# A change to a kernel

A Trainium2 kernel in raw Bass. Each change is traced through the code before it is run; then its result is given, and at the end why.

## The inputs

The reference program's inputs, by name, type and shape:

~~~text
x: float32 [4, 256, 256]
ctx_1024: float32 [4, 256, 128]
L0_attn_weight_qkv: float32 [768, 256]
L0_attn_weight_out: float32 [256, 256]
L0_xattn_in_proj_w: float32 [256, 128]
L0_xattn_conv_w: float32 [256, 4]
L0_xattn_conv_b: float32 [256]
L0_xattn_x_proj_w: float32 [40, 256]
L0_xattn_dt_proj_w: float32 [256, 8]
L0_xattn_dt_proj_b: float32 [256]
L0_xattn_A_log: float32 [256, 16]
L0_xattn_D: float32 [256]
L0_ffn_w_gate: float32 [1024, 256]
L0_ffn_w_up: float32 [1024, 256]
L0_ffn_w_down: float32 [256, 1024]
~~~

## The kernel

This version passes the check below. Parts that the changes do not touch are left out, as marked.

~~~python
import concourse.bass as bass
from concourse import mybir
from contextlib import ExitStack
ALU = mybir.AluOpType
ACT = mybir.ActivationFunctionType
AX = mybir.AxisListType
F32 = mybir.dt.float32
BF16 = mybir.dt.bfloat16
P = 128
L, N, E = 4, 256, 256
H, DH = 16, 16
B, S, DM = 4, 256, 128
DI, DS, DC, DR = 256, 16, 4, 8
FI = 1024
T = L * N
NT = T // P
HALF = DI // P
BT = B * S
BANK = 512
ATT_SCALE = DH ** -0.5
LN_EPS = 1e-5
Q_EPS = 1e-5
MAGIC = 1.5 * 2.0 ** 23
MASKED = -1e30
NPAR = DC + 3 + DS
BC = 2 * DS
PARTS = 3
def build(nc, xt, x, wqkv, wo, ctxt, inp, par, xproj, dtproj, wgate, wup, wdown, out):
    with ExitStack() as ctx:
        def sb(name, shape, dt=F32):
            return ctx.enter_context(nc.sbuf_tensor(name, shape, dt))
        def psum(name, shape, dt=F32):
            return ctx.enter_context(nc.psum_tensor(name, shape, dt))
        def sem(name):
            return ctx.enter_context(nc.semaphore(name))
        ident = sb("ident", [P, P])
        ident_bf = sb("ident_bf", [P, P], BF16)
        ones = sb("ones", [P, P])
# ... lines 39 to 45 left out
        xt_sb = sb("xt_sb", [P, 2, T])
        wqkv_sb = sb("wqkv_sb", [P, 2, 3 * E])
        wo_sb = sb("wo_sb", [P, 2, E])
        ctx_sb = sb("ctx_sb", [DM, BT])
        inp_sb = sb("inp_sb", [DM, DI])
        par_sb = sb("par_sb", [P, HALF, NPAR])
        xproj_sb = sb("xproj_sb", [P, HALF, PARTS * BC + DR])
        dtproj_sb = sb("dtproj_sb", [DR, DI])
        wraw = sb("wraw", [P, 3, 2048])
        wq = sb("wq", [P, 3, 2048], BF16)
        qkv = sb("qkv", [P, NT, 3 * E])
        sc = sb("sc", [P, L, L, 2 * H])
        mx = sb("mx", [P, L, 2 * H])
        den = sb("den", [P, L, 2 * H])
        ot_sb = sb("ot_sb", [P, 2, T])
        x1 = sb("x1", [P, NT, E])
        u = sb("u", [P, HALF, BT])
        delta = sb("delta", [P, HALF, BT])
        a_neg = sb("a_neg", [P, HALF, DS])
        dt_lo = sb("dt_lo", [DR, BT])
        mid = sb("mid", [PARTS * BC, BT], BF16)
        bc3 = sb("bc3", [PARTS * BC, BT], BF16)
# ... lines 68 to 76 left out
        wsum = sb("wsum", [P, 3])
        wscale = sb("wscale", [P, 3])
        thr = sb("thr", [P, 3])
        nthr = sb("nthr", [P, 3])
# ... lines 81 to 90 left out
        oscale = sb("oscale", [P, NT])
        prod = [a[:].rearrange("p k (l w) -> p (k l) w", l=2) for a in (state, cs)]
        o_sb = y[:].rearrange("p h (l w) -> p (h l) w", l=2)
        du = xt_sb
        rest = ctx_sb[0:PARTS * BC, :]
        conv = delta
        soft = y
# ... lines 98 to 109 left out
        p_y = psum("p_y", [P, 2 * BANK])
        p_b = [psum("p_b0", [P, 2 * BANK]), psum("p_b1", [P, 2 * BANK])]
        p_c = psum("p_c", [P, 2 * BANK])
        s_ctx, s_par, s_proj, s_xt, s_wqkv, s_x, s_wo = map(sem, ["s_ctx", "s_par", "s_proj", "s_xt", "s_wqkv", "s_x", "s_wo"])
        s_wraw = [sem(f"s_wraw{i}") for i in range(3)]
        s_out = [sem("s_out0"), sem("s_out1")]
        s_const = sem("s_const")
# ... lines 117 to 119 left out
        s_act = sem("s_act")
        s_pool = sem("s_pool")
        s_xin = sem("s_xin")
        s_conv = sem("s_conv")
        s_u = sem("s_u")
        s_qkv = sem("s_qkv")
        s_qkv_sb = sem("s_qkv_sb")
        s_xdbl = sem("s_xdbl")
        s_dtlo = sem("s_dtlo")
        s_high = sem("s_high")
        s_bc = sem("s_bc")
        s_dt0 = sem("s_dt0")
        s_dt1 = sem("s_dt1")
        s_soft = sem("s_soft")
        s_wabs = sem("s_wabs")
        s_x2 = sem("s_x2")
        s_gscale = sem("s_gscale")
        s_wscale = sem("s_wscale")
# ... lines 138 to 140 left out
        s_wtot = sem("s_wtot")
        s_wq = sem("s_wq")
        s_qk = sem("s_qk")
        s_qkr = sem("s_qkr")
        s_sub = sem("s_sub")
        s_exp = sem("s_exp")
        s_prob = sem("s_prob")
        s_pv = sem("s_pv")
        s_du = sem("s_du")
        s_brep, s_crep, s_dbu, s_decay, s_scan, s_csb, s_cs, s_sum = map(
            sem, ["s_brep", "s_crep", "s_dbu", "s_decay", "s_scan", "s_csb", "s_cs", "s_sum"])
        s_zero = sem("s_zero")
        s_y = sem("s_y")
        s_ddiag = sem("s_ddiag")
        s_ot = sem("s_ot")
        s_ot_sb = sem("s_ot_sb")
# ... lines 157 to 172 left out
        block = ctx.enter_context(nc.Block())
        def cols(c):
            return slice(c * BANK, (c + 1) * BANK)
        @block.sync
        def _(sp):
            sp.dma_start(ctx_sb[:], ctxt).then_inc(s_ctx, 16)
            sp.dma_start(inp_sb[:], inp).then_inc(s_ctx, 16)
            sp.dma_start(par_sb[:], par).then_inc(s_par, 16)
            sp.dma_start(xt_sb[:], xt).then_inc(s_xt, 16)
            sp.dma_start(wqkv_sb[:], wqkv).then_inc(s_wqkv, 16)
            sp.dma_start(xproj_sb[:], xproj).then_inc(s_proj, 16)
            sp.dma_start(dtproj_sb[:], dtproj).then_inc(s_proj, 16)
            for i, w in enumerate((wgate, wup, wdown)):
                sp.dma_start(wraw[:, i, :], w).then_inc(s_wraw[i], 16)
            sp.dma_start(wo_sb[:], wo).then_inc(s_wo, 16)
            sp.dma_start(x_sb[:], x).then_inc(s_x, 16)
            with sp.Fori(0, NT // 2) as pair:
                for k in range(2):
                    t = pair * 2 + k
                    sp.wait_ge(s_fin, t + 1)
                    sp.dma_start(out[:, bass.ds(t, 1), :], fin[:, k:k + 1, 0:E]).then_inc(s_out[k], 16)
            for k in range(2):
                sp.wait_ge(s_out[k], 16 * NT // 2)
        @block.tensor
        def _(pe):
            pe.wait_ge(s_ctx, 32)
            for h in range(HALF):
                for c in range(2):
                    mm = pe.matmul((p_y, p_b[0])[h][:, cols(c)], inp_sb[:, h * P:(h + 1) * P], ctx_sb[:, cols(c)],
                                   start=True, stop=True)
                mm.then_inc(s_xin, 1)
            def qkv_tile(t):
                if t >= 2:
                    pe.wait_ge(s_qkv_sb, t - 1)
                for lo, hi in ((0, BANK), (BANK, 3 * E)):
                    for e in range(2):
                        mm = pe.matmul((p_b[1], p_c)[t % 2][:, lo:hi], xt_sb[:, e, t * P:(t + 1) * P],
                                       wqkv_sb[:, e, lo:hi], start=(e == 0), stop=(e == 1))
                mm.then_inc(s_qkv, 1)
            pe.wait_ge(s_xt, 16)
            pe.wait_ge(s_wqkv, 16)
            for t in range(4):
                qkv_tile(t)
            pe.wait_ge(s_proj, 32)
            pe.wait_ge(s_u, 2)
            for dst, lo, hi in ((p_b[0], PARTS * BC, PARTS * BC + DR), (p_y, 0, PARTS * BC)):
                for c in range(2):
                    for h in range(HALF):
                        mm = pe.matmul(dst[0:hi - lo, cols(c)], xproj_sb[:, h, lo:hi], u[:, h, cols(c)],
                                       start=(h == 0), stop=(h == 1))
                mm.then_inc(s_xdbl, 1)
            for t in range(4, 6):
                qkv_tile(t)
            pe.wait_ge(s_dtlo, 1)
            for h in range(HALF):
                if h == 1:
                    pe.wait_ge(s_bc, 1)
                for c in range(2):
                    mm = pe.matmul((p_b[0], p_y)[h][:, cols(c)], dtproj_sb[:, h * P:(h + 1) * P], dt_lo[:, cols(c)],
                                   start=True, stop=True)
                mm.then_inc((s_dt0, s_dt1)[h], 1)
            for t in range(6, NT):
                qkv_tile(t)
            pe.wait_ge(s_const, 4)
            pe.wait_ge(s_wabs, 3)
            pe.wait_ge(s_qkv_sb, NT)
            pe.matmul(p_c[:, 0:3], ones[:], wsum[:], start=True, stop=True).then_inc(s_wtot, 1)
            pe.wait_ge(s_wscale, 1)
            pe.wait_ge(s_du, 1)
            for g in range(2):
                pe.wait_ge(s_pv, g + 1)
                for tt in range(4):
                    for e in range(2):
                        t = g * 4 + tt
                        mm = pe.transpose((p_c, p_b[0])[g][:, e * BANK + tt * P:e * BANK + (tt + 1) * P],
                                          o_sb[:, t // 2, (t % 2) * E + e * P:(t % 2) * E + (e + 1) * P], ident[:])
                mm.then_inc(s_ot, 1)
            def rep(dst, row, c):
                return pe.matmul(dst[:, cols(c)], sel[:, bass.ds(row, 1), :], bc3[:, cols(c)], start=True, stop=True)
            def b_row(i, r, k, c, first=False):
                if not first:
                    pe.wait_ge(s_scan, i * 2 - 3 + c)
                rep(p_b[k], r, c).then_inc(s_brep, 1)
            def c_row(i, r, first=False):
                if not first:
                    pe.wait_ge(s_csb, i)
                rep(p_c, DS + r, 0)
                rep(p_c, DS + r, 1).then_inc(s_crep, 1)
            def d_u(h, c):
                pe.matmul(p_y[:, cols(c)], d_diag[:, h, :], u[:, h, cols(c)], start=True, stop=False)
            def sum_state(i, k, c, stop=False):
                pe.wait_ge(s_cs, i * 2 + c + 1)
                pe.matmul(p_y[:, cols(c)], ident[:], cs[:, k, cols(c)], start=False, stop=stop).then_inc(s_sum, 1)
            pe.wait_ge(s_wo, 16)
            pe.wait_ge(s_du, 2)
            for g in range(2):
                pe.wait_ge(s_ot_sb, g + 1)
                for tt in range(4):
                    for e in range(2):
                        mm = pe.matmul((p_y, p_b[1])[g][:, tt * E:(tt + 1) * E],
                                       ot_sb[:, e, (g * 4 + tt) * P:(g * 4 + tt + 1) * P], wo_sb[:, e, :],
                                       start=(e == 0), stop=(e == 1))
                mm.then_inc(s_oproj, 1)
                if g == 0:
                    pe.wait_ge(s_sel, 1)
                    pe.wait_ge(s_bc, 2)
                    pe.wait_ge(s_ot_sb, 2)
                    for c in range(2):
                        b_row(0, 0, 0, c, first=True)
                    c_row(0, 0, first=True)
            pe.wait_ge(s_res1, 2)
            pe.wait_ge(s_ddiag, 1)
            for c in range(2):
# ... lines 286 to 291 left out
            c_row(2, 2)
            def row(i, r, k, stop=False, start=None):
                for c in range(2):
                    b_row(i, r, k, c)
                    if start is not None:
                        pe.wait_ge(s_y, c + 1)
                        d_u(start, c)
                    sum_state(i - 3, 1 - k, c, stop=stop)
                c_row(i, r)
# ... lines 301 to 313 left out
            for g in range(2):
                pe.wait_ge(s_yz, g + 1)
                for tt in range(4):
                    b, c = g * 2 + tt // 2, tt % 2
                    for h in range(HALF):
                        mm = pe.transpose(p_b[g][:, tt * E + h * P:tt * E + (h + 1) * P],
                                          y[:, h, b * S + c * P:b * S + (c + 1) * P], ident[:])
                mm.then_inc(s_yt, 1)
            pe.wait_ge(s_csb, 2 * DS)
            for g in range(2):
# ... lines 324 to 330 left out
            def gate_up(t, first=False):
                for c in range(2):
                    if not first:
                        pe.wait_ge(s_hid, 2 * t + c - 1)
                    for i, dst in ((0, p_y), (1, p_b[0])):
                        w = wq[:, i, :].rearrange("p (e o) -> p e o", e=2)
                        for e in range(2):
                            mm = pe.matmul(dst[:, cols(c)], xqt[:, e, bass.ds(t * P, P)], w[:, e, cols(c)],
                                           start=(e == 0), stop=(e == 1))
                    mm.then_inc(s_gu, 1)
            wd = wq[:, 2, :].rearrange("p (k o) -> p k o", k=8)
            def turn_down(t, k, first=False):
                pe.wait_ge(s_hq, t + 1)
                dst = p_b[1][:, cols(k)].bitcast(BF16)
                for j in range(8):
                    mm = pe.transpose(dst[:, j * P:(j + 1) * P], hq[:, k, j * P:(j + 1) * P], ident_bf[:])
                mm.then_inc(s_hqtp, 1)
                pe.wait_ge(s_hqt, t + 1)
                if not first:
                    pe.wait_ge(s_res3, t - 1)
                for j in range(8):
                    mm = pe.matmul(p_c[:, k * BANK:k * BANK + E], hqt[:, k, j, :], wd[:, j, :],
                                   start=(j == 0), stop=(j == 7))
                mm.then_inc(s_down, 1)
            pe.wait_ge(s_wq, 3)
            pe.wait_ge(s_xqt, 1)
            pe.wait_ge(s_x2, 1)
# ... lines 358 to 371 left out
        def _(act):
            n_act = [0]
            def link(ins):
                n_act[0] += 1
                ins.then_inc(s_act, 1)
                act.wait_ge(s_act, n_act[0])
            def qkv_out(t):
                act.wait_ge(s_qkv, t + 1)
                act.activation(qkv[:, t, :], (p_b[1], p_c)[t % 2][:, 0:3 * E], ACT.Copy).then_inc(s_qkv_sb, 1)
            for h in range(HALF):
                act.wait_ge(s_conv, h + 1)
                act.activation(u[:, h, :], conv[:, h, :], ACT.Silu).then_inc(s_u, 1)
                qkv_out(2 * h)
                qkv_out(2 * h + 1)
            act.wait_ge(s_xdbl, 1)
            act.activation(dt_lo[:], p_b[0][0:DR, :], ACT.Copy).then_inc(s_dtlo, 1)
            act.wait_ge(s_xdbl, 2)
            act.activation(bc3[:], p_y[0:PARTS * BC, :], ACT.Copy).then_inc(s_high, 1)
            qkv_out(4)
            qkv_out(5)
            for h in range(HALF):
                act.wait_ge((s_dt0, s_dt1)[h], 1)
                link(act.activation(soft[:, h, :], (p_b[0], p_y)[h][:], ACT.Abs, bias=par_sb[:, h, DC + 1:DC + 2]))
                if h == 0:
                    qkv_out(6)
            qkv_out(7)
            link(act.activation(soft[:], soft[:], ACT.Exp, scale=-1.0))
            link(act.activation(a_neg[:], par_sb[:, :, DC + 3:], ACT.Exp))
            for h in range(HALF):
                act.activation(soft[:, h, :], soft[:, h, :], ACT.Ln, bias=1.0).then_inc(s_soft, 1)
            link(act.activation(a_neg[:], a_neg[:], ACT.Copy, scale=-1.0))
            act.wait_ge(s_sub, 1)
            act.activation(sc[:], sc[:], ACT.Exp, scale=ATT_SCALE).then_inc(s_exp, 1)
            for g in range(2):
                act.wait_ge(s_ot, g + 1)
                act.activation(ot_sb[:, :, g * BANK:(g + 1) * BANK],
                               (p_c, p_b[0])[g][:].rearrange("p (e t) -> p e t", e=2), ACT.Copy).then_inc(s_ot_sb, 1)
            act.wait_ge(s_zero, 1)
            act.wait_ge(s_du, 2)
            def decays(h, i, n, k, first=False):
                if not first:
                    act.wait_ge(s_scan, i * 2 - 2)
                act.activation(decay[:, k, :, 1:S], delta[:, h, :].rearrange("p (b s) -> p b s", b=B)[:, :, 1:S],
                               ACT.Exp, scale=a_neg[:, h, bass.ds(n, 1)]).then_inc(s_decay, 1)
            def c_out(i, k, first=False):
                if not first:
                    act.wait_ge(s_cs, i * 2 - 2)
                act.wait_ge(s_crep, i + 1)
                act.activation(c_rep[:, k, :], p_c[:], ACT.Copy).then_inc(s_csb, 1)
            for k in range(2):
                decays(0, k, k, k, first=True)
# ... lines 423 to 430 left out
            for c in range(2):
                act.wait_ge(s_sum, 2 * DS - 1 + c)
                act.activation(y[:, 0, cols(c)], p_y[:, cols(c)], ACT.Copy).then_inc(s_y, 1)
            with act.Fori(0, (DS - 2) // 2) as pair:
                for k in range(2):
# ... lines 436 to 439 left out
            for g in range(2):
                act.wait_ge(s_xr, g + 1)
                for t in range(4 * g, 4 * g + 4):
                    ins = act.activation(xqf[:, t, :], x2[:, t, :], ACT.Identity, scale=xr[:, t:t + 1], bias=magic[:])
                ins.then_inc(s_xqf, 1)
            for g in range(2):
                act.wait_ge(s_xqtp, g + 1)
                act.activation(xqt[:, :, g * BANK:(g + 1) * BANK],
                               p_c[:, cols(g)].bitcast(BF16).rearrange("p (e t) -> p e t", e=2),
                               ACT.Copy).then_inc(s_xqt, 1)
            def gates(t, k, first=False):
                if not first:
                    act.wait_ge(s_hid, 2 * t - 2)
                for c in range(2):
                    act.wait_ge(s_gu, 2 * t + c + 1)
                    act.activation(gate[:, k, cols(c)], p_y[:, cols(c)], ACT.Silu,
                                   scale=gscale[:, bass.ds(t * 2 + c, 1)]).then_inc(s_gate, 1)
            def scaled(t, k, first=False):
                act.wait_ge(s_hr, t + 1)
                if not first:
                    act.wait_ge(s_hq, t - 1)
                act.activation(qf[:, k, :], hid[:, k, :], ACT.Identity, scale=hr2[:, k:k + 1],
                               bias=magic[:]).then_inc(s_qf, 1)
            def turned(t, k, first=False):
                act.wait_ge(s_hqtp, t + 1)
                if not first:
                    act.wait_ge(s_down, t - 1)
                act.activation(hqt[:, k, :, :].rearrange("p j t -> p (j t)"), p_b[1][:, cols(k)].bitcast(BF16),
                               ACT.Copy).then_inc(s_hqt, 1)
            act.wait_ge(s_gscale, 1)
            gates(0, 0, first=True)
# ... lines 471 to 488 left out
        def _(pool):
            n_pool = [0]
            def link(ins):
                n_pool[0] += 1
                ins.then_inc(s_pool, 1)
                pool.wait_ge(s_pool, n_pool[0])
            pool.memset(ones[:], 1.0).then_inc(s_const, 1)
            pool.memset(magic[:], MAGIC).then_inc(s_const, 1)
            pool.memset(mhalf[:], -0.5).then_inc(s_const, 1)
            link(pool.memset(pick[:], 0.0))
            for q in range(PARTS):
                link(pool.affine_select(out=pick[:], in_=pick[:], compare_op=ALU.not_equal, fill=1.0, base=-q * BC,
                                        pattern=[[-1, BC]], channel_multiplier=1))
            pool.wait_ge(s_const, 3)
            link(pool.affine_select(out=ident[:], in_=ones[:], compare_op=ALU.is_equal, fill=0.0, base=0,
                                    pattern=[[-1, P]], channel_multiplier=1))
            pool.tensor_copy(ident_bf[:], ident[:]).then_inc(s_const, 1)
            pool.memset(decay[:], 0.0).then_inc(s_zero, 1)
            pool.wait_ge(s_qkv_sb, NT)
            qs = qkv[:].rearrange("p (l h) w -> p l h w", l=L)
            for m in range(L):
                if m >= 2:
                    pool.wait_ge(s_qkr, m - 1)
                pool.tensor_tensor(prod[m % 2][:, m:, :].rearrange("p l (h e) -> p l h e", h=2), qs[:, m:, :, 0:E],
                                   qs[:, m:m + 1, :, E:2 * E].to_broadcast([P, L - m, 2, E]),
                                   ALU.mult).then_inc(s_qk, 1)
            def times_c(i, k, first=False):
                pool.wait_ge(s_csb, i + 1)
                for c in range(2):
                    if not first:
                        pool.wait_ge(s_sum, i * 2 - 3 + c)
                    pool.wait_ge(s_scan, i * 2 + c + 1)
                    pool.tensor_tensor(cs[:, k, cols(c)], state[:, k, cols(c)], c_rep[:, k, cols(c)],
                                       ALU.mult).then_inc(s_cs, 1)
            pool.wait_ge(s_var, 2)
            pool.tensor_tensor(rstd[:], vv[:], mhalf[:], ALU.pow).then_inc(s_rstd, 1)
            pool.wait_ge(s_pv, 2)
            for k in range(2):
                times_c(k, k, first=True)
# ... lines 528 to 534 left out
            def ints(t, k, first=False):
                pool.wait_ge(s_qf, t + 1)
                if not first:
                    pool.wait_ge(s_hqtp, t - 1)
                pool.tensor_tensor(spare[:, k:k + 1], mhalf[:, 0:1], mhalf[:, 0:1], ALU.mult)
                pool.tensor_scalar(hq[:, k, :], qf[:, k, :], -MAGIC, 1.0, ALU.add, ALU.mult).then_inc(s_hq, 1)
            def norm(t, k, first=False):
                pool.wait_ge(s_var3, t + 1)
                if not first:
                    pool.wait_ge(s_fin, t - 1)
                pool.tensor_tensor(rstd[:, k:k + 1], vv[:, k:k + 1], mhalf[:, 0:1], ALU.pow).then_inc(s_rstd3, 1)
# ... lines 546 to 559 left out
        def _(dve):
            n_dve = [0]
            def link(ins):
                n_dve[0] += 1
                ins.then_inc(s_dve, 1)
                dve.wait_ge(s_dve, n_dve[0])
            dve.memset(sc[:], MASKED).then_inc(s_masked, 1)
            dve.wait_ge(s_pool, 4)
            dve.tensor_copy(sel[:], pick[:].unsqueeze(2).to_broadcast([PARTS * BC, BC, P])).then_inc(s_sel, 1)
            dve.wait_ge(s_par, 16)
            for h in range(HALF):
                dve.wait_ge(s_xin, h + 1)
                xin = (p_y, p_b[0])[h][:].rearrange("p (b s) -> p b s", b=B)
                acc = conv[:, h, :].rearrange("p (b s) -> p b s", b=B)
                link(dve.tensor_scalar(conv[:, h, :], (p_y, p_b[0])[h][:], par_sb[:, h, DC - 1:DC], par_sb[:, h, DC:DC + 1],
                                       ALU.mult, ALU.add))
                for j in range(1, DC):
                    ins = dve.scalar_tensor_tensor(acc[:, :, j:], xin[:, :, 0:S - j], par_sb[:, h, DC - 1 - j:DC - j],
                                                   acc[:, :, j:], ALU.mult, ALU.add)
                    if j < DC - 1:
                        link(ins)
                ins.then_inc(s_conv, 1)
            dve.wait_ge(s_const, 4)
            for h in range(HALF):
                ins = dve.tensor_scalar(d_diag[:, h, :], ident[:], par_sb[:, h, DC + 2:DC + 3], None, ALU.mult)
            ins.then_inc(s_ddiag, 1)
            for i in range(3):
                dve.wait_ge(s_wraw[i], 16)
                dve.tensor_reduce(wsum[:, i:i + 1], wraw[:, i, :], AX.X, ALU.add,
                                  apply_absolute_value=True).then_inc(s_wabs, 1)
            dve.wait_ge(s_high, 1)
            link(dve.tensor_tensor(rest, p_y[0:PARTS * BC, :], bc3[:], ALU.subtract))
            link(dve.tensor_copy(mid[:], rest))
            dve.tensor_tensor(bc3[2 * BC:, :], rest[2 * BC:, :], mid[2 * BC:, :], ALU.subtract).then_inc(s_bc, 1)
            dve.tensor_copy(bc3[BC:2 * BC, :], mid[BC:2 * BC, :]).then_inc(s_bc, 1)
            for h in range(HALF):
                dve.wait_ge(s_soft, h + 1)
                link(dve.tensor_scalar(delta[:, h, :], (p_b[0], p_y)[h][:], par_sb[:, h, DC + 1:DC + 2], 0.0,
                                       ALU.add, ALU.max))
                link(dve.tensor_tensor(delta[:, h, :], delta[:, h, :], soft[:, h, :], ALU.add))
                if h == 0:
                    dve.wait_ge(s_qkv, NT)
                dve.tensor_tensor(du[:, h, :], delta[:, h, :], u[:, h, :], ALU.mult).then_inc(s_du, 1)
            def ternary(i):
                link(dve.tensor_scalar(wq[:, i, :], wraw[:, i, :], nthr[:, i:i + 1], None, ALU.is_lt))
                dve.scalar_tensor_tensor(wq[:, i, :], wraw[:, i, :], thr[:, i:i + 1], wq[:, i, :], ALU.is_gt,
                                         ALU.subtract).then_inc(s_wq, 1)
            dve.wait_ge(s_wtot, 1)
            dve.tensor_scalar(wscale[:], p_c[:, 0:3], 1.0 / (FI * E), Q_EPS, ALU.mult, ALU.add).then_inc(s_wscale, 1)
            dve.wait_ge(s_wscale, 1)
            link(dve.tensor_scalar(thr[:], wscale[:], 0.5, None, ALU.mult))
            link(dve.tensor_scalar(nthr[:], wscale[:], -0.5, None, ALU.mult))
            ternary(0)
            dve.wait_ge(s_masked, 1)
            for m in range(L):
                dve.wait_ge(s_qk, m + 1)
                dve.tensor_reduce(sc[:, m:, m, :], prod[m % 2][:, m:, :].rearrange("p l (h d) -> p l h d", d=DH), AX.X,
                                  ALU.add).then_inc(s_qkr, 1)
            dve.wait_ge(s_qkr, 4)
            scv = sc[:].rearrange("p l m g -> p l g m")
            link(dve.tensor_reduce(mx[:], scv, AX.X, ALU.max))
            dve.tensor_tensor(sc[:], sc[:], mx[:].unsqueeze(2).to_broadcast([P, L, L, 2 * H]),
                              ALU.subtract).then_inc(s_sub, 1)
            ternary(1)
            dve.wait_ge(s_exp, 1)
            link(dve.tensor_reduce(den[:], scv, AX.X, ALU.add))
            link(dve.reciprocal(den[:], den[:]))
            dve.tensor_tensor(sc[:], sc[:], den[:].unsqueeze(2).to_broadcast([P, L, L, 2 * H]),
                              ALU.mult).then_inc(s_prob, 1)
            dve.wait_ge(s_prob, 1)
            qs = qkv[:].rearrange("p (l h) w -> p l h w", l=L)
            for g in range(2):
                for m in range(2 * g + 2):
                    lo = max(m, 2 * g)
                    for l in range(lo, 2 * g + 2):
                        dst = o_sb[:, l, :] if m == 0 else prod[m % 2][:, l, :]
                        ins = dve.tensor_tensor(
                            dst.rearrange("p (h q d) -> p h q d", h=2, d=DH),
                            qs[:, m, :, 2 * E:].rearrange("p h (q d) -> p h q d", d=DH),
                            sc[:, l, m, :].rearrange("p (h q) -> p h q", h=2).unsqueeze(3).to_broadcast([P, 2, H, DH]),
                            ALU.mult)
                    link(ins)
                    if m:
                        ins = dve.tensor_tensor(o_sb[:, lo:2 * g + 2, :], o_sb[:, lo:2 * g + 2, :],
                                                prod[m % 2][:, lo:2 * g + 2, :], ALU.add)
                        if m < 2 * g + 1:
                            link(ins)
                ins.then_inc(s_pv, 1)
            ternary(2)
            def inject(h, i, k, c):
                dve.wait_ge(s_brep, i * 2 + c + 1)
                dve.tensor_tensor(p_b[k][:, cols(c)], du[:, h, cols(c)], p_b[k][:, cols(c)],
                                  ALU.mult).then_inc(s_dbu, 1)
            def scan(i, k, following, first=False):
                dve.wait_ge(s_decay, i + 1)
                dec = decay[:, k, :, :].rearrange("p b s -> p (b s)")
                for c in range(2):
                    if following is not None:
                        inject(following, i + 1, 1 - k, c)
                    dve.wait_ge(s_dbu, i * 2 + c + 1)
                    if not first:
                        dve.wait_ge(s_cs, i * 2 - 3 + c)
                    dve.tensor_tensor_scan(state[:, k, cols(c)], dec[:, cols(c)], p_b[k][:, cols(c)], 0.0,
                                           ALU.mult, ALU.add).then_inc(s_scan, 1)
            def stats(a, lo, n):
                for t in range(lo, lo + n):
                    ins = dve.bn_stats(bn[:, t, :], a[:, t, :])
                link(ins)
                for t in range(lo, lo + n):
                    ins = dve.bn_aggr(mv[:, t, :], bn[:, t, :])
                link(ins)
                dve.tensor_scalar(vv[:, lo:lo + n], mv[:, lo:lo + n, 1], LN_EPS, None, ALU.add).then_inc(s_var, 1)
            def standardise(a, lo, n):
                for t in range(lo, lo + n):
                    ins = dve.tensor_scalar(a[:, t, :], a[:, t, :], mv[:, t, 0:1], rstd[:, t:t + 1],
                                            ALU.subtract, ALU.mult)
                return ins
            dve.wait_ge(s_x, 16)
            for g in range(2):
                dve.wait_ge(s_oproj, g + 1)
                dve.tensor_tensor(x1[:, g * 4:(g + 1) * 4, :], x_sb[:, g * 4:(g + 1) * 4, :],
                                  (p_y, p_b[1])[g][:].rearrange("p (t e) -> p t e", e=E), ALU.add).then_inc(s_res1, 1)
                dve.wait_ge(s_res1, g + 1)
                stats(x1, 4 * g, 4)
# ... lines 684 to 750 left out
            def normalise(t, k):
                dve.wait_ge(s_rstd3, t + 1)
                dve.tensor_scalar(fin[:, k, 0:E], fin[:, k, 0:E], mv[:, k, 0:1], rstd[:, k:k + 1], ALU.subtract,
                                  ALU.mult).then_inc(s_fin, 1)
# ... lines 755 to 783 left out
def kernel(x, ctx_1024, L0_attn_weight_qkv, L0_attn_weight_out, L0_xattn_in_proj_w, L0_xattn_conv_w,
# ... lines 785 to 789 left out
    def rows(w, n):
        return np.ascontiguousarray(np.asarray(w).reshape(n, P, -1).transpose(1, 0, 2))
# ... lines 792 to 812 left out
    args = [nc.dram_tensor(name, a.shape, mybir.dt.from_np(a.dtype), kind="ExternalInput").ap()
            for name, a in arrays.items()]
    out = nc.dram_tensor("out", (P, NT, E), F32, kind="ExternalOutput").ap()
# ... lines 816 to 819 left out
~~~

## The check

Each version is built for the chip and then run in the instruction-level simulator with its race detector on. The run must end, and the outputs must be finite and agree with the reference within bounds. A version can fail by a data race, a semaphore race, a deadlock, NaN or inf, wrong values, a read of memory that it has not written, or a refusal by the build. The simulator fills memory that was never written with NaN and refuses most reads of bytes that still belong to an earlier tile. The race detector takes semaphore waits and drains, with what follows from them, as order. Queue order serves between TensorE's matmuls and transposes, except in the row-tile case below; on another engine it does not order a compute instruction's write after an earlier compute instruction's read, whatever the distance. It also counts as data races, when nothing orders them, two engines on one PSUM bank and 32-partition quadrant, reads included; two matmuls from different row tiles of one tiling mode into one bank and quadrant; and two Pool instructions in which different Q7 cores both read or both write the same 16 partitions, the cores being counted from each operand's start partition. A wait on an engine's compute instruction covers its earlier compute instructions. Most reads of SBUF or PSUM bytes last written under another tensor's name are refused, padding included.

## Change 1, to the kernel above

~~~diff
--- before.py
+++ after.py
@@ -61,6 +61,7 @@
         x1 = sb("x1", [P, NT, E])
         u = sb("u", [P, HALF, BT])
         delta = sb("delta", [P, HALF, BT])
+        du = sb("du", [P, HALF, BT])
         a_neg = sb("a_neg", [P, HALF, DS])
         dt_lo = sb("dt_lo", [DR, BT])
         mid = sb("mid", [PARTS * BC, BT], BF16)
@@ -91,7 +92,6 @@
         oscale = sb("oscale", [P, NT])
         prod = [a[:].rearrange("p k (l w) -> p (k l) w", l=2) for a in (state, cs)]
         o_sb = y[:].rearrange("p h (l w) -> p (h l) w", l=2)
-        du = xt_sb
         rest = ctx_sb[0:PARTS * BC, :]
         conv = delta
         soft = y
@@ -110,7 +110,7 @@
         p_y = psum("p_y", [P, 2 * BANK])
         p_b = [psum("p_b0", [P, 2 * BANK]), psum("p_b1", [P, 2 * BANK])]
         p_c = psum("p_c", [P, 2 * BANK])
-        s_ctx, s_par, s_proj, s_xt, s_wqkv, s_x, s_wo = map(sem, ["s_ctx", "s_par", "s_proj", "s_xt", "s_wqkv", "s_x", "s_wo"])
+        s_inp, s_ctx0, s_ctx1, s_par, s_proj, s_xt, s_wqkv, s_x, s_wo = map(sem, ["s_inp", "s_ctx0", "s_ctx1", "s_par", "s_proj", "s_xt", "s_wqkv", "s_x", "s_wo"])
         s_wraw = [sem(f"s_wraw{i}") for i in range(3)]
         s_out = [sem("s_out0"), sem("s_out1")]
         s_const = sem("s_const")
@@ -146,6 +146,11 @@
         s_exp = sem("s_exp")
         s_prob = sem("s_prob")
         s_pv = sem("s_pv")
+        s_abs = sem("s_abs")
+        s_pv3 = sem("s_pv3")
+        s_tap = sem("s_tap")
+        s_relu = sem("s_relu")
+        s_rest = sem("s_rest")
         s_du = sem("s_du")
         s_brep, s_crep, s_dbu, s_decay, s_scan, s_csb, s_cs, s_sum = map(
             sem, ["s_brep", "s_crep", "s_dbu", "s_decay", "s_scan", "s_csb", "s_cs", "s_sum"])
@@ -173,10 +178,16 @@
         block = ctx.enter_context(nc.Block())
         def cols(c):
             return slice(c * BANK, (c + 1) * BANK)
+        def pv(engine, dst, l, m):
+            return engine.tensor_tensor(
+                dst.rearrange("p (h q d) -> p h q d", h=2, d=DH),
+                qkv[:, 2 * m:2 * m + 2, 2 * E:].rearrange("p h (q d) -> p h q d", d=DH),
+                sc[:, l, m, :].rearrange("p (h q) -> p h q", h=2).unsqueeze(3).to_broadcast([P, 2, H, DH]), ALU.mult)
         @block.sync
         def _(sp):
-            sp.dma_start(ctx_sb[:], ctxt).then_inc(s_ctx, 16)
-            sp.dma_start(inp_sb[:], inp).then_inc(s_ctx, 16)
+            sp.dma_start(inp_sb[:], inp).then_inc(s_inp, 16)
+            for c in range(2):
+                sp.dma_start(ctx_sb[:, cols(c)], ctxt[:, cols(c)]).then_inc((s_ctx0, s_ctx1)[c], 16)
             sp.dma_start(par_sb[:], par).then_inc(s_par, 16)
             sp.dma_start(xt_sb[:], xt).then_inc(s_xt, 16)
             sp.dma_start(wqkv_sb[:], wqkv).then_inc(s_wqkv, 16)
@@ -195,9 +206,11 @@
                 sp.wait_ge(s_out[k], 16 * NT // 2)
         @block.tensor
         def _(pe):
-            pe.wait_ge(s_ctx, 32)
+            pe.wait_ge(s_inp, 16)
             for h in range(HALF):
                 for c in range(2):
+                    if h == 0:
+                        pe.wait_ge((s_ctx0, s_ctx1)[c], 16)
                     mm = pe.matmul((p_y, p_b[0])[h][:, cols(c)], inp_sb[:, h * P:(h + 1) * P], ctx_sb[:, cols(c)],
                                    start=True, stop=True)
                 mm.then_inc(s_xin, 1)
@@ -211,42 +224,31 @@
                 mm.then_inc(s_qkv, 1)
             pe.wait_ge(s_xt, 16)
             pe.wait_ge(s_wqkv, 16)
-            for t in range(4):
+            for t in range(3):
                 qkv_tile(t)
             pe.wait_ge(s_proj, 32)
             pe.wait_ge(s_u, 2)
-            for dst, lo, hi in ((p_b[0], PARTS * BC, PARTS * BC + DR), (p_y, 0, PARTS * BC)):
+            for c in range(2):
+                for h in range(HALF):
+                    mm = pe.matmul(p_b[0][0:PARTS * BC + DR, cols(c)], xproj_sb[:, h, :], u[:, h, cols(c)],
+                                   start=(h == 0), stop=(h == 1))
+            mm.then_inc(s_xdbl, 1)
+            qkv_tile(3)
+            pe.wait_ge(s_const, 4)
+            pe.wait_ge(s_wabs, 3)
+            pe.matmul(p_y[:, 0:3], ones[:], wsum[:], start=True, stop=True).then_inc(s_wtot, 1)
+            pe.wait_ge(s_dtlo, 1)
+            for h in range(HALF):
+                if h == 0:
+                    pe.wait_ge(s_wscale, 1)
+                else:
+                    pe.wait_ge(s_rest, 1)
                 for c in range(2):
-                    for h in range(HALF):
-                        mm = pe.matmul(dst[0:hi - lo, cols(c)], xproj_sb[:, h, lo:hi], u[:, h, cols(c)],
-                                       start=(h == 0), stop=(h == 1))
-                mm.then_inc(s_xdbl, 1)
-            for t in range(4, 6):
-                qkv_tile(t)
-            pe.wait_ge(s_dtlo, 1)
-            for h in range(HALF):
-                if h == 1:
-                    pe.wait_ge(s_bc, 1)
-                for c in range(2):
-                    mm = pe.matmul((p_b[0], p_y)[h][:, cols(c)], dtproj_sb[:, h * P:(h + 1) * P], dt_lo[:, cols(c)],
+                    mm = pe.matmul((p_y, p_b[0])[h][:, cols(c)], dtproj_sb[:, h * P:(h + 1) * P], dt_lo[:, cols(c)],
                                    start=True, stop=True)
                 mm.then_inc((s_dt0, s_dt1)[h], 1)
-            for t in range(6, NT):
+            for t in range(4, NT):
                 qkv_tile(t)
-            pe.wait_ge(s_const, 4)
-            pe.wait_ge(s_wabs, 3)
-            pe.wait_ge(s_qkv_sb, NT)
-            pe.matmul(p_c[:, 0:3], ones[:], wsum[:], start=True, stop=True).then_inc(s_wtot, 1)
-            pe.wait_ge(s_wscale, 1)
-            pe.wait_ge(s_du, 1)
-            for g in range(2):
-                pe.wait_ge(s_pv, g + 1)
-                for tt in range(4):
-                    for e in range(2):
-                        t = g * 4 + tt
-                        mm = pe.transpose((p_c, p_b[0])[g][:, e * BANK + tt * P:e * BANK + (tt + 1) * P],
-                                          o_sb[:, t // 2, (t % 2) * E + e * P:(t % 2) * E + (e + 1) * P], ident[:])
-                mm.then_inc(s_ot, 1)
             def rep(dst, row, c):
                 return pe.matmul(dst[:, cols(c)], sel[:, bass.ds(row, 1), :], bc3[:, cols(c)], start=True, stop=True)
             def b_row(i, r, k, c, first=False):
@@ -263,9 +265,19 @@
             def sum_state(i, k, c, stop=False):
                 pe.wait_ge(s_cs, i * 2 + c + 1)
                 pe.matmul(p_y[:, cols(c)], ident[:], cs[:, k, cols(c)], start=False, stop=stop).then_inc(s_sum, 1)
+            pe.wait_ge(s_qkv_sb, NT)
+            pe.wait_ge(s_relu, 2)
             pe.wait_ge(s_wo, 16)
-            pe.wait_ge(s_du, 2)
-            for g in range(2):
+            for g in range(2):
+                pe.wait_ge(s_pv, g + 1)
+                if g == 1:
+                    pe.wait_ge(s_ot_sb, 1)
+                for tt in range(4):
+                    for e in range(2):
+                        t = g * 4 + tt
+                        mm = pe.transpose(p_c[:, e * BANK + tt * P:e * BANK + (tt + 1) * P],
+                                          o_sb[:, t // 2, (t % 2) * E + e * P:(t % 2) * E + (e + 1) * P], ident[:])
+                mm.then_inc(s_ot, 1)
                 pe.wait_ge(s_ot_sb, g + 1)
                 for tt in range(4):
                     for e in range(2):
@@ -276,10 +288,9 @@
                 if g == 0:
                     pe.wait_ge(s_sel, 1)
                     pe.wait_ge(s_bc, 2)
-                    pe.wait_ge(s_ot_sb, 2)
                     for c in range(2):
                         b_row(0, 0, 0, c, first=True)
-                    c_row(0, 0, first=True)
+            c_row(0, 0, first=True)
             pe.wait_ge(s_res1, 2)
             pe.wait_ge(s_ddiag, 1)
             for c in range(2):
@@ -378,34 +389,43 @@
             def qkv_out(t):
                 act.wait_ge(s_qkv, t + 1)
                 act.activation(qkv[:, t, :], (p_b[1], p_c)[t % 2][:, 0:3 * E], ACT.Copy).then_inc(s_qkv_sb, 1)
+            act.wait_ge(s_par, 16)
+            for h in range(HALF):
+                act.wait_ge(s_xin, h + 1)
+                act.activation(conv[:, h, :], (p_y, p_b[0])[h][:], ACT.Identity, scale=par_sb[:, h, DC - 1:DC],
+                               bias=par_sb[:, h, DC:DC + 1]).then_inc(s_tap, 1)
             for h in range(HALF):
                 act.wait_ge(s_conv, h + 1)
                 act.activation(u[:, h, :], conv[:, h, :], ACT.Silu).then_inc(s_u, 1)
-                qkv_out(2 * h)
-                qkv_out(2 * h + 1)
+                if h == 0:
+                    qkv_out(0)
+            link(act.activation(a_neg[:], par_sb[:, :, DC + 3:], ACT.Exp))
+            qkv_out(1)
+            qkv_out(2)
             act.wait_ge(s_xdbl, 1)
-            act.activation(dt_lo[:], p_b[0][0:DR, :], ACT.Copy).then_inc(s_dtlo, 1)
-            act.wait_ge(s_xdbl, 2)
-            act.activation(bc3[:], p_y[0:PARTS * BC, :], ACT.Copy).then_inc(s_high, 1)
-            qkv_out(4)
-            qkv_out(5)
+            act.activation(dt_lo[:], p_b[0][PARTS * BC:PARTS * BC + DR, :], ACT.Copy).then_inc(s_dtlo, 1)
+            act.activation(bc3[:], p_b[0][0:PARTS * BC, :], ACT.Copy).then_inc(s_high, 1)
+            qkv_out(3)
             for h in range(HALF):
                 act.wait_ge((s_dt0, s_dt1)[h], 1)
-                link(act.activation(soft[:, h, :], (p_b[0], p_y)[h][:], ACT.Abs, bias=par_sb[:, h, DC + 1:DC + 2]))
-                if h == 0:
-                    qkv_out(6)
+                act.activation(soft[:, h, :], (p_y, p_b[0])[h][:], ACT.Abs,
+                               bias=par_sb[:, h, DC + 1:DC + 2]).then_inc(s_abs, 1)
+                act.wait_ge(s_abs, h + 1)
+                act.activation(soft[:, h, :], soft[:, h, :], ACT.Exp, scale=-1.0).then_inc(s_act, 1)
+                n_act[0] += 1
+                qkv_out(4 + h)
+            act.wait_ge(s_act, n_act[0])
+            for h in range(HALF):
+                act.activation(soft[:, h, :], soft[:, h, :], ACT.Ln, bias=1.0).then_inc(s_soft, 1)
+            qkv_out(6)
+            link(act.activation(a_neg[:], a_neg[:], ACT.Copy, scale=-1.0))
             qkv_out(7)
-            link(act.activation(soft[:], soft[:], ACT.Exp, scale=-1.0))
-            link(act.activation(a_neg[:], par_sb[:, :, DC + 3:], ACT.Exp))
-            for h in range(HALF):
-                act.activation(soft[:, h, :], soft[:, h, :], ACT.Ln, bias=1.0).then_inc(s_soft, 1)
-            link(act.activation(a_neg[:], a_neg[:], ACT.Copy, scale=-1.0))
             act.wait_ge(s_sub, 1)
             act.activation(sc[:], sc[:], ACT.Exp, scale=ATT_SCALE).then_inc(s_exp, 1)
             for g in range(2):
                 act.wait_ge(s_ot, g + 1)
-                act.activation(ot_sb[:, :, g * BANK:(g + 1) * BANK],
-                               (p_c, p_b[0])[g][:].rearrange("p (e t) -> p e t", e=2), ACT.Copy).then_inc(s_ot_sb, 1)
+                act.activation(ot_sb[:, :, g * BANK:(g + 1) * BANK], p_c[:].rearrange("p (e t) -> p e t", e=2),
+                               ACT.Copy).then_inc(s_ot_sb, 1)
             act.wait_ge(s_zero, 1)
             act.wait_ge(s_du, 2)
             def decays(h, i, n, k, first=False):
@@ -504,14 +524,24 @@
                                     pattern=[[-1, P]], channel_multiplier=1))
             pool.tensor_copy(ident_bf[:], ident[:]).then_inc(s_const, 1)
             pool.memset(decay[:], 0.0).then_inc(s_zero, 1)
-            pool.wait_ge(s_qkv_sb, NT)
             qs = qkv[:].rearrange("p (l h) w -> p l h w", l=L)
-            for m in range(L):
-                if m >= 2:
-                    pool.wait_ge(s_qkr, m - 1)
-                pool.tensor_tensor(prod[m % 2][:, m:, :].rearrange("p l (h e) -> p l h e", h=2), qs[:, m:, :, 0:E],
-                                   qs[:, m:m + 1, :, E:2 * E].to_broadcast([P, L - m, 2, E]),
-                                   ALU.mult).then_inc(s_qk, 1)
+            for l in range(L):
+                pool.wait_ge(s_qkv_sb, 2 * l + 2)
+                if l >= 2:
+                    pool.wait_ge(s_qkr, l - 1)
+                pool.tensor_tensor(prod[l % 2][:, 0:l + 1, :].rearrange("p m (h e) -> p m h e", h=2),
+                                   qs[:, 0:l + 1, :, E:2 * E],
+                                   qs[:, l:l + 1, :, 0:E].to_broadcast([P, l + 1, 2, E]), ALU.mult).then_inc(s_qk, 1)
+            pool.wait_ge(s_prob, 1)
+            for m in range(L - 1):
+                dst = o_sb[:, L - 1, :] if m == 0 else prod[1][:, m, :]
+                ins = pv(pool, dst, L - 1, m)
+            link(ins)
+            for m in range(1, L - 1):
+                ins = pool.tensor_tensor(o_sb[:, L - 1, :], o_sb[:, L - 1, :], prod[1][:, m, :], ALU.add)
+                if m == 1:
+                    link(ins)
+            ins.then_inc(s_pv3, 1)
             def times_c(i, k, first=False):
                 pool.wait_ge(s_csb, i + 1)
                 for c in range(2):
@@ -566,13 +596,10 @@
             dve.memset(sc[:], MASKED).then_inc(s_masked, 1)
             dve.wait_ge(s_pool, 4)
             dve.tensor_copy(sel[:], pick[:].unsqueeze(2).to_broadcast([PARTS * BC, BC, P])).then_inc(s_sel, 1)
-            dve.wait_ge(s_par, 16)
-            for h in range(HALF):
-                dve.wait_ge(s_xin, h + 1)
+            for h in range(HALF):
+                dve.wait_ge(s_tap, h + 1)
                 xin = (p_y, p_b[0])[h][:].rearrange("p (b s) -> p b s", b=B)
                 acc = conv[:, h, :].rearrange("p (b s) -> p b s", b=B)
-                link(dve.tensor_scalar(conv[:, h, :], (p_y, p_b[0])[h][:], par_sb[:, h, DC - 1:DC], par_sb[:, h, DC:DC + 1],
-                                       ALU.mult, ALU.add))
                 for j in range(1, DC):
                     ins = dve.scalar_tensor_tensor(acc[:, :, j:], xin[:, :, 0:S - j], par_sb[:, h, DC - 1 - j:DC - j],
                                                    acc[:, :, j:], ALU.mult, ALU.add)
@@ -588,64 +615,64 @@
                 dve.tensor_reduce(wsum[:, i:i + 1], wraw[:, i, :], AX.X, ALU.add,
                                   apply_absolute_value=True).then_inc(s_wabs, 1)
             dve.wait_ge(s_high, 1)
-            link(dve.tensor_tensor(rest, p_y[0:PARTS * BC, :], bc3[:], ALU.subtract))
+            dve.tensor_tensor(rest, p_b[0][0:PARTS * BC, :], bc3[:], ALU.subtract).then_inc(s_rest, 1)
+            dve.wait_ge(s_wtot, 1)
+            dve.tensor_scalar(wscale[:], p_y[:, 0:3], 1.0 / (FI * E), Q_EPS, ALU.mult, ALU.add).then_inc(s_wscale, 1)
+            dve.wait_ge(s_rest, 1)
             link(dve.tensor_copy(mid[:], rest))
             dve.tensor_tensor(bc3[2 * BC:, :], rest[2 * BC:, :], mid[2 * BC:, :], ALU.subtract).then_inc(s_bc, 1)
             dve.tensor_copy(bc3[BC:2 * BC, :], mid[BC:2 * BC, :]).then_inc(s_bc, 1)
-            for h in range(HALF):
-                dve.wait_ge(s_soft, h + 1)
-                link(dve.tensor_scalar(delta[:, h, :], (p_b[0], p_y)[h][:], par_sb[:, h, DC + 1:DC + 2], 0.0,
-                                       ALU.add, ALU.max))
-                link(dve.tensor_tensor(delta[:, h, :], delta[:, h, :], soft[:, h, :], ALU.add))
-                if h == 0:
-                    dve.wait_ge(s_qkv, NT)
-                dve.tensor_tensor(du[:, h, :], delta[:, h, :], u[:, h, :], ALU.mult).then_inc(s_du, 1)
-            def ternary(i):
-                link(dve.tensor_scalar(wq[:, i, :], wraw[:, i, :], nthr[:, i:i + 1], None, ALU.is_lt))
+            dve.wait_ge(s_wscale, 1)
+            dve.tensor_scalar(thr[:], wscale[:], 0.5, None, ALU.mult)
+            link(dve.tensor_scalar(nthr[:], wscale[:], -0.5, None, ALU.mult))
+            for h in range(HALF):
+                dve.wait_ge(s_abs, h + 1)
+                dve.tensor_scalar(delta[:, h, :], (p_y, p_b[0])[h][:], par_sb[:, h, DC + 1:DC + 2], 0.0,
+                                  ALU.add, ALU.max).then_inc(s_relu, 1)
+            def below(i):
+                return dve.tensor_scalar(wq[:, i, :], wraw[:, i, :], nthr[:, i:i + 1], None, ALU.is_lt)
+            def above(i):
                 dve.scalar_tensor_tensor(wq[:, i, :], wraw[:, i, :], thr[:, i:i + 1], wq[:, i, :], ALU.is_gt,
                                          ALU.subtract).then_inc(s_wq, 1)
-            dve.wait_ge(s_wtot, 1)
-            dve.tensor_scalar(wscale[:], p_c[:, 0:3], 1.0 / (FI * E), Q_EPS, ALU.mult, ALU.add).then_inc(s_wscale, 1)
-            dve.wait_ge(s_wscale, 1)
-            link(dve.tensor_scalar(thr[:], wscale[:], 0.5, None, ALU.mult))
-            link(dve.tensor_scalar(nthr[:], wscale[:], -0.5, None, ALU.mult))
-            ternary(0)
+            link(below(0))
+            above(0)
+            for h in range(HALF):
+                dve.wait_ge(s_soft, h + 1)
+                link(dve.tensor_tensor(delta[:, h, :], delta[:, h, :], soft[:, h, :], ALU.add))
+                dve.tensor_tensor(du[:, h, :], delta[:, h, :], u[:, h, :], ALU.mult).then_inc(s_du, 1)
             dve.wait_ge(s_masked, 1)
-            for m in range(L):
-                dve.wait_ge(s_qk, m + 1)
-                dve.tensor_reduce(sc[:, m:, m, :], prod[m % 2][:, m:, :].rearrange("p l (h d) -> p l h d", d=DH), AX.X,
-                                  ALU.add).then_inc(s_qkr, 1)
+            for l in range(L):
+                if l == L - 1:
+                    link(below(1))
+                    above(1)
+                dve.wait_ge(s_qk, l + 1)
+                dve.tensor_reduce(sc[:, l, 0:l + 1, :], prod[l % 2][:, 0:l + 1, :].rearrange("p m (h d) -> p m h d", d=DH),
+                                  AX.X, ALU.add).then_inc(s_qkr, 1)
             dve.wait_ge(s_qkr, 4)
             scv = sc[:].rearrange("p l m g -> p l g m")
             link(dve.tensor_reduce(mx[:], scv, AX.X, ALU.max))
             dve.tensor_tensor(sc[:], sc[:], mx[:].unsqueeze(2).to_broadcast([P, L, L, 2 * H]),
                               ALU.subtract).then_inc(s_sub, 1)
-            ternary(1)
+            below(2)
             dve.wait_ge(s_exp, 1)
             link(dve.tensor_reduce(den[:], scv, AX.X, ALU.add))
             link(dve.reciprocal(den[:], den[:]))
             dve.tensor_tensor(sc[:], sc[:], den[:].unsqueeze(2).to_broadcast([P, L, L, 2 * H]),
                               ALU.mult).then_inc(s_prob, 1)
             dve.wait_ge(s_prob, 1)
-            qs = qkv[:].rearrange("p (l h) w -> p l h w", l=L)
-            for g in range(2):
-                for m in range(2 * g + 2):
-                    lo = max(m, 2 * g)
-                    for l in range(lo, 2 * g + 2):
-                        dst = o_sb[:, l, :] if m == 0 else prod[m % 2][:, l, :]
-                        ins = dve.tensor_tensor(
-                            dst.rearrange("p (h q d) -> p h q d", h=2, d=DH),
-                            qs[:, m, :, 2 * E:].rearrange("p h (q d) -> p h q d", d=DH),
-                            sc[:, l, m, :].rearrange("p (h q) -> p h q", h=2).unsqueeze(3).to_broadcast([P, 2, H, DH]),
-                            ALU.mult)
-                    link(ins)
-                    if m:
-                        ins = dve.tensor_tensor(o_sb[:, lo:2 * g + 2, :], o_sb[:, lo:2 * g + 2, :],
-                                                prod[m % 2][:, lo:2 * g + 2, :], ALU.add)
-                        if m < 2 * g + 1:
-                            link(ins)
-                ins.then_inc(s_pv, 1)
-            ternary(2)
+            pv(dve, o_sb[:, 0, :], 0, 0)
+            pv(dve, o_sb[:, 1, :], 1, 0)
+            link(pv(dve, prod[0][:, 0, :], 1, 1))
+            dve.tensor_tensor(o_sb[:, 1, :], o_sb[:, 1, :], prod[0][:, 0, :], ALU.add).then_inc(s_pv, 1)
+            pv(dve, o_sb[:, 2, :], 2, 0)
+            pv(dve, prod[0][:, 1, :], 2, 1)
+            link(pv(dve, prod[0][:, 2, :], 2, 2))
+            link(dve.tensor_tensor(prod[0][:, 1, :], prod[0][:, 1, :], prod[0][:, 2, :], ALU.add))
+            dve.tensor_tensor(o_sb[:, 2, :], o_sb[:, 2, :], prod[0][:, 1, :], ALU.add)
+            link(pv(dve, prod[0][:, 3, :], 3, 3))
+            dve.wait_ge(s_pv3, 1)
+            dve.tensor_tensor(o_sb[:, 3, :], o_sb[:, 3, :], prod[0][:, 3, :], ALU.add).then_inc(s_pv, 1)
+            above(2)
             def inject(h, i, k, c):
                 dve.wait_ge(s_brep, i * 2 + c + 1)
                 dve.tensor_tensor(p_b[k][:, cols(c)], du[:, h, cols(c)], p_b[k][:, cols(c)],
~~~

### Trace

1. Hunks in order.
- `du` becomes its own `sb("du", [P, HALF, BT])`, 8192 bytes per partition; the alias `du = xt_sb` goes.
- `s_ctx` becomes `s_inp`, `s_ctx0`, `s_ctx1`; new `s_abs`, `s_pv3`, `s_tap`, `s_relu`, `s_rest`.
- Helper `pv`; the context load is split by column half.
- TensorE: one 104-row xproj product in `p_b[0]`; `wtot` moves to `p_y`; dt products swap to `(p_y, p_b[0])`; both transpose groups use `p_c`.
- ScalarE: first conv tap, reordered `qkv_out`, dt_lo from partitions 96 to 103, per-half softplus.
- Pool: scores by row `l`; three of the four products of `l = 3`.
- VectorE: conv without tap, early `wscale`, `below`/`above`, hand-written pv.

2. Load and conv. TensorE waits `s_inp` 16, then `s_ctx0` or `s_ctx1` 16 before each h=0 column half. Each semaphore has one DMA, so 16 means all landed, as the Trainium skill's DMA page requires. ScalarE waits `s_par` and `s_xin` h+1, writes `conv[:, h, :]` and increments `s_tap`. VectorE no longer waits `s_par` or `s_xin`; are `par_sb` and PSUM ordered for it? Yes: `dve.wait_ge(s_tap, h + 1)` follows an ACT instruction behind both waits. At h=0 VectorE reads `p_y` while ScalarE reads `p_b[0]`, which are different banks.

3. The xproj product. 3·32+8 = 104 output partitions, 512 columns per matmul, one bank each. `p_b[0]` was last read by conv h=1: `s_conv` 2 leads to `s_u` 2, which TensorE waits on. ScalarE reads partitions 96:104 into `dt_lo`, starting on a quadrant, then 0:96 into `bc3`; `s_high` lets VectorE in after both. The subtraction into `rest` (in `ctx_sb`) follows `s_high`, well after the last `ctx_sb` matmul.

4. `wtot` in `p_y`. Its last readers were the h=0 tap and conv, closed by `s_u` 2. TensorE waits `s_wabs` 3; VectorE issues those three reductions before waiting on `s_high`, so there is no cycle. The dt product h=0 into `p_y` waits `s_wscale` 1, which follows the VectorE read of `p_y`; h=1 into `p_b[0]` waits `s_rest` 1 and, earlier, `s_dtlo`. Both earlier readers of `p_b[0]` are done.

5. qkv tiles. Tiles 0 to 2 run, with tile 2 needing `s_qkv_sb` 1 from `qkv_out(0)`, placed after Silu h=0. Does Silu h=1 depend on TensorE past there? Only on `s_conv` 2, from `s_xin` 2, already issued. Tile 3 needs 2, and `qkv_out(1)` precedes `s_xdbl`. Tile 4 needs 3, tile 5 needs 4 from `qkv_out(3)`, tile 6 needs 5, tile 7 needs 6. ScalarE issues out(4) and out(5) after the abs of each half, whose dt products precede tile 4. No deadlock.

6. ScalarE softplus. `n_act` is 1 after the a_neg link; the two Exps make 3, and `act.wait_ge(s_act, n_act[0])` waits 3 before Ln. Each Exp waits `s_abs` h+1 after its Abs. The negation of a_neg is long after its Exp was waited.

7. VectorE relu. It waits `s_abs` h+1, so the ScalarE read of that bank pair is over. The `delta` write over `conv` follows Silu through the ScalarE chain. Is relu's result visible to `delta + soft` without a link? `link(below(0))` stands between, and a wait covers earlier instructions. `thr` has no link of its own; the `nthr` link covers it. The `rest` to `mid` edge is `dve.wait_ge(s_rest, 1)`. `du` is written by VectorE under its own name before `s_du`, so the dropped `s_qkv` wait protected nothing that remains.

8. Scores. Pool at l=0 waits `s_qkv_sb` 2, at l=1 4, at l=2 6 and `s_qkr` 1, at l=3 8 and `s_qkr` 2. Slot l%2 is thus reread only after its reduce. Shapes are [P, l+1, 2, 256], reduced as [P, l+1, 32, 16] into `sc[:, l, 0:l+1, :]`. That is q of l times k of m, the old lower triangle; the rest stays MASKED, ordered by `s_masked`. Before l=3 VectorE does `below(1)` linked, then `above(1)`.

9. Pool pv. After `s_prob` 1 it writes `o_sb[:, 3, :]` and `prod[1][:, 1:3, :]`. `o_sb` is `y`, also `soft`; could VectorE still be reading `soft`? Its reads precede `s_prob` on VectorE, so they are covered. `prod[1]` was last read by the l=3 reduce, also before `s_prob`. The link covers m=0..2, the m=1 add is linked, and the m=2 add raises `s_pv3`. Every operand covers 128 partitions in SBUF, so each Q7 core stays on its own lanes.

10. VectorE pv. Row 1: product linked, then add, `s_pv` 1. Row 2: link, linked add inside `prod[0]`, then add to `o_sb[:, 2, :]`. The row 3 product is linked, which also covers the row 2 add; after `s_pv3` the final add raises `s_pv` 2. Sums run over m = 0..l in each row. `below(2)` is followed by several links before `above(2)`.

11. TensorE output group. `s_qkv_sb` 8 frees `p_c` and `p_b[1]`; `s_relu` 2 frees `p_y` and `p_b[0]`, ScalarE's abs reads included through `s_abs`. g=0 transposes rows 0 and 1 into `p_c`; g=1 waits `s_ot_sb` 1 before reusing `p_c`. The early `b_row` uses `p_b[0]`, no longer a transpose target, so the dropped `s_ot_sb` 2 wait is not needed there. `c_row(0, 0)` into `p_c` now follows the loop, after `s_ot_sb` 2. VectorE reaches `s_pv` 2 without waiting on `s_brep`, and Pool's `s_var` wait comes after its `s_pv3`. No cycle appears.

12. Later reuse. Pool's `times_c` writes `cs`, which is `prod[1]`, after `s_pv` 2, past its own pv reads. VectorE's last read of `prod[0]` precedes `s_pv` 2, and `dve.wait_ge(s_oproj, g + 1)` at g=1 follows from it. The first scan calls are left out, so their exact place is not claimed.

13. Space. Growth is 8192 bytes; many buffers are left out, so the total cannot be formed.

14. Forecast: no printed line breaks an order, a count or a shape. The riskiest new access is Pool's write of `o_sb[:, 3, :]` over `soft`, closed by `pool.wait_ge(s_prob, 1)`. What doubt remains lies in the unprinted SBUF total and first scan calls. The version is expected to pass.

Verdict before the run: it passes the check (chance of passing: 85 in 100).

### Result

The version passed the check.

## Why change 1 passed

A near version failed with a data race:

~~~text
PsumBankConflict: PSUM bank conflict (core 0): DVE READ(p_y) and the earlier Activation READ(p_y) both use PSUM bank 0, partitions 0-31, and nothing orders them: the earlier instruction is Activation instruction #12 and engine DVE is only synchronized with Activation instructions through #10.
Prior Instruction I-764 : ACT Activation wait:S[s_dt0]>=1 out=[dt.float32@y_set:[[2048, 128], [1, 1024]]] in=[dt.float32@p_y_set:[[1024, 128], [1, 1024]], dt.float32@par_sb_set+5:[[46, 128], [1, 1]], 1, 0] func=ActivationFunctionType.Abs  update:S[s_act]++1
[cut]
~~~

From that version to this one:

~~~diff
--- before.py
+++ after.py
@@ -147,4 +147,5 @@
         s_prob = sem("s_prob")
         s_pv = sem("s_pv")
+        s_abs = sem("s_abs")
         s_pv3 = sem("s_pv3")
         s_tap = sem("s_tap")
@@ -408,5 +409,7 @@
             for h in range(HALF):
                 act.wait_ge((s_dt0, s_dt1)[h], 1)
-                link(act.activation(soft[:, h, :], (p_y, p_b[0])[h][:], ACT.Abs, bias=par_sb[:, h, DC + 1:DC + 2]))
+                act.activation(soft[:, h, :], (p_y, p_b[0])[h][:], ACT.Abs,
+                               bias=par_sb[:, h, DC + 1:DC + 2]).then_inc(s_abs, 1)
+                act.wait_ge(s_abs, h + 1)
                 act.activation(soft[:, h, :], soft[:, h, :], ACT.Exp, scale=-1.0).then_inc(s_act, 1)
                 n_act[0] += 1
@@ -624,5 +627,5 @@
             link(dve.tensor_scalar(nthr[:], wscale[:], -0.5, None, ALU.mult))
             for h in range(HALF):
-                dve.wait_ge((s_dt0, s_dt1)[h], 1)
+                dve.wait_ge(s_abs, h + 1)
                 dve.tensor_scalar(delta[:, h, :], (p_y, p_b[0])[h][:], par_sb[:, h, DC + 1:DC + 2], 0.0,
                                   ALU.add, ALU.max).then_inc(s_relu, 1)
~~~

The likeliest break is the relu on VectorE. It moved ahead of the softplus and now reads `(p_y, p_b[0])[h]`, the same banks that ScalarE's `ACT.Abs` reads. Both engines only read, yet the check counts two engines on one PSUM bank and quadrant as a race, reads included. The Trainium skill's PSUM page says the same of the hardware: ScalarE-read with VectorE-read raises a collision.

The line that orders them is `dve.wait_ge(s_abs, h + 1)`, fed by the Abs itself.

The near version waited on `(s_dt0, s_dt1)[h]`, which orders VectorE only after the matmul. Its Abs incremented `s_act`, and VectorE did not wait on that before this read. The message names this pair: "DVE READ(p_y) and the earlier Activation READ(p_y)", with the Abs as I-764 and instruction #12, and DVE synchronized only through #10. Counting ScalarE's printed compute instructions in this version (two taps, Silu, `qkv_out(0)`, Silu, a_neg, `qkv_out(1)`, `qkv_out(2)`, dt_lo, bc3) makes #10 the bc3 copy behind `s_high`, likely the last one VectorE had waited for.

In the earlier passing kernel the read came after `dve.wait_ge(s_soft, h + 1)`, and Ln follows the Abs through links.

The trace in hindsight. The forecast was right. Step 7 decided it, with "It waits `s_abs` h+1, so the ScalarE read of that bank pair is over"; step 11 used the same chain to free the banks for TensorE.

Step 4 is false in "Both earlier readers of `p_b[0]` are done": since the xproj product there are three, the dt_lo copy, the bc3 copy and the `rest` subtraction. All three are covered by `s_rest` 1, because the subtraction follows `s_high`. Step 8 says that the slot is "reread" only after its reduce; what Pool does there is rewrite it, and the order given holds for that write.

Steps 12 and 13 met left-out lines. The pass settles that the new `du` fits in SBUF, and that the unprinted first scan calls raised nothing in the simulator.

Step 14 ranked Pool's write over `soft` as riskiest; the near run failed at the step 7 read.

To carry over. When a read of PSUM is moved earlier on one engine, check that it waits on the other engine's last access to that bank, a read included, and not merely on the matmul that filled it.
